# A change to a kernel

A Trainium2 kernel in raw Bass. Each change is traced through the code before it is run; then its result is given, and at the end why.

## The inputs

From the reference program:

~~~python
kernel_name = 'mk_decoder_preln_d1_seqx_r4_41ae4d'
~~~

The reference program's inputs, by name, type and shape:

~~~text
x: float32 [8, 512, 256]
ctx_1024: float32 [8, 64, 256]
mask_SxS2_ik1: int32 [512, 64]
L0_attn_w_q: float32 [16, 64, 256]
L0_attn_w_k: float32 [16, 64, 256]
L0_attn_w_v: float32 [16, 64, 256]
L0_attn_w_o: float32 [1024, 256]
L0_xattn_Wq: float32 [256, 256]
L0_xattn_bq: float32 [256]
L0_xattn_Wk: float32 [256, 256]
L0_xattn_bk: float32 [256]
L0_xattn_Wv: float32 [256, 256]
L0_xattn_bv: float32 [256]
L0_ffn_w1_w: float32 [1024, 256]
L0_ffn_w1_s: float32 [1024]
L0_ffn_w2_w: float32 [1024, 256]
L0_ffn_w2_s: float32 [1024]
L0_ffn_h1_w: float32 [1024, 1024]
L0_ffn_h1_s: float32 [1024]
L0_ffn_h2_w: float32 [1024, 1024]
L0_ffn_h2_s: float32 [1024]
L0_ffn_w3_w: float32 [256, 1024]
L0_ffn_w3_s: float32 [256]
~~~

## The kernel

This version passes the check below. Parts that the changes do not touch are left out, as marked.

~~~python
import concourse.bass as bass
from concourse import mybir
from contextlib import ExitStack
B, T, C, H = 8, 512, 256, 16
NT = 4
NEG = -1e30
EPS = 1e-5
NG, NP = B * H, B * H // 2
FIRST_BYTE = 16512
class Waits:
    def __init__(self, e):
        self.e, self.at = e, {}
    def wait_ge(self, sem, n):
        if n > self.at.get(sem.name, 0):
            self.at[sem.name] = n
            self.e.wait_ge(sem, n)
HEAD = {
    "PE": """
        idle.0 rows.0.0 rows.0.1 idle.1 v.0 k.0 q.0 k.1 v.1 v.2 S.0.3 S.0.2 S.0.1 q.1 v.3 S.1.3 S.1.2 k.2 T.0.2
        v.4 T.0.1 T.0.0 S.1.1 q.2 k.3 AV.0.0 AV.0.1 S.2.3 T.1.2 S.2.2 q.3 T.1.1 S.2.1 T.1.0 k.4 q.4 v.5 S.3.3
        S.3.2 AV.1.0 AV.1.1 T.2.0 T.2.2 v.6 v.7 T.2.1 S.3.1 AV.2.0 S.4.3 AV.2.1 O.1 T.3.2 S.4.2 T.3.0 S.4.1
        T.3.1 k.5 q.5 AV.3.0 AV.3.1 O.2 S.5.3 S.5.2 T.4.2 T.4.0 k.6 rows.1.0 T.4.1 S.5.1 AV.4.0 rows.1.1 q.6
# ... lines 23 to 53 left out
BATCH = {
# ... lines 55 to 100 left out
TAIL = {
    "PE": """
# ... lines 103 to 109 left out
        S.63.3 S.63.2 xv.0 xv.1 xf.0 xf.1 T.62.1 S.63.1 T.62.0 xc xs.0 AV.62.0 O.61 AV.62.1 T.63.0 T.63.2 xpt.0
        T.63.1 O.62 xo.0.0 xo.0.1 AV.63.0 AV.63.1 xv.2 xv.3 xt.0.1.0 xt.0.1.1 ft.2 O.63 O.64 g.0.0 u.0.0 g.0.1
        u.0.1 g.0.2 u.0.2 g.0.3 u.0.3 g.0.4 u.0.4 g.0.5 u.0.5 g.0.6 u.0.6 g.0.7 u.0.7 ft.3""",
    "ACT": """
        yo.52.0 e.53.1.0 e.53.0.1 yo.52.1 e.53.0.0 vh.56 ph.53.2.0 ph.53.2.1 e.54.3.0 kh.55 e.54.2.0 vh.57
# ... lines 115 to 134 left out
    "DVE": """
# ... lines 136 to 155 left out
        xvl.1 xr.0 ys.62.1 pl.63.0.0 pl.63.2.1 xpl.0 pl.63.0.1 pl.63.1.0 pl.63.1.1 xoa.0.0 os.62 fl.7 pl.63.2.0
        xoa.0.1 lsum.0.1 ys.63.0 fl.8 xva.2 ys.63.1 lnorm.0.1 xva.3 flag.2 fl.9 xtl.0.1.0 xtl.0.1.1 fl.10 fm.2
        fl.11 xvl.2 xvl.3 os.63 os.64 hm.0.0 hm.0.1 hl.0.0 hm.0.2 hl.0.1 hm.0.3 hl.0.2 hl.0.3 hm.0.4 fl.12
        hl.0.4 hm.0.5 lsum.1.0 flag.3 hl.0.5 fm.3 hm.0.6 hm.0.7 lnorm.1.0 hl.0.6 hl.0.7 fl.13 fl.14 fl.15 fl.16""",
    "POOL": """
        yl.51 n.53.3.1 n.53.2.0 n.53.3.0 n.53.2.1 lpow.0.0 yh.52 n.53.1.1 n.53.1.0 n.53.0.1 yl.52 n.53.0.0
        n.54.3.0 n.54.2.1 n.54.3.1 n.54.2.0 n.54.0.0 n.54.1.1 n.54.0.1 n.54.1.0 yh.53 yl.53 n.55.3.1 n.55.2.1
        n.55.3.0 n.55.0.1 n.55.1.0 n.55.1.1 n.55.0.0 yh.54 yl.54 n.55.2.0 n.56.2.1 n.56.3.1 n.56.3.0 n.56.2.0
        n.56.1.1 n.56.0.0 n.56.0.1 n.56.1.0 yh.55 yl.55 n.57.2.1 n.57.2.0 n.57.3.0 n.57.3.1 n.57.1.0 n.57.0.0
        n.57.0.1 yh.56 yl.56 n.57.1.1 n.58.3.0 n.58.2.0 n.58.3.1 n.58.2.1 n.58.0.0 n.58.1.0 yh.57 yl.57 n.58.0.1
        n.58.1.1 n.59.3.0 n.59.2.0 n.59.2.1 n.59.0.1 n.59.3.1 n.59.1.0 n.59.0.0 yh.58 yl.58 n.59.1.1 n.60.2.1
        n.60.3.0 n.60.2.0 n.60.3.1 n.60.0.0 n.60.1.1 n.60.0.1 n.60.1.0 yh.59 yl.59 n.61.3.1 n.61.2.0 n.61.2.1
        n.61.3.0 n.61.0.0 n.61.0.1 n.61.1.1 n.61.1.0 yh.60 yl.60 n.62.2.1 n.62.3.0 n.62.2.0 n.62.3.1 n.62.0.1
        n.62.1.0 n.62.0.0 n.62.1.1 yh.61 yl.61 n.63.2.1 pz n.63.3.1 n.63.3.0 n.63.2.0 n.63.1.1 n.63.0.1 n.63.0.0
        n.63.1.0 yh.62 yl.62 lpow.0.1 yh.63 yl.63 hh.0.0 hh.0.2 hh.0.4 lpow.1.0""",
    "SP": """
        xload.0 st.6 mb ld.0 ld.1 ld.2 ld.3 ld.6 ld.5 ld.4 ld.7 ld.8 ld.9 ld.10 ld.11 ld.13 ld.14 st.7 ld.12
        ld.15 xload.1 ld.16""",
}
def steps(text):
    return [(k, *map(int, a)) for k, *a in (t.split(".") for t in text.split())]
def batch(engine, c):
    out = []
    for t in BATCH[engine].split():
        kind, lag, *a = t.split(":")
        if kind in ("ls", "lc", "rs", "ln0", "ln2", "tt2", "rows", "rows_high", "rows_low"):
            n, end = c + int(lag), B
        else:
            n, end = 8 * c + 6 + int(lag), NP + (kind in ("O", "os"))
        if n < end:
            out.append((kind, n, *map(int, a)))
    return out
BY_BLOCK = 2
SUM_H = {3: "sumld", 5: "sums", 6: "sumst", 7: "sumlook"}
def later():
    ln = ("lsum", "lpow", "lnorm")
    def xs(b):
        return [(f"xs{k}", b) for k in range(1, 5)] + [("xe", b), ("xr", b)]
    def xt(b, which):
        return [(k, b, which, j) for k in ("xt", "xth", "xtl")[b >= BY_BLOCK:] for j in range(2)]
    def norm(b, which):
        return [(k, b, which) for k in ln] + [("tv" if which else "tt", b)] * (b >= BY_BLOCK)
    def xpt(b):
        return [("xpt", b), ("xph", b), ("xpl", b)]
    def xo(b):
        return [(k, b, tt) for k in ("xo", "xoa") for tt in range(2)] + [("xst", b)] + norm(b, 1)
    def also(b, at):
        n = b + 1
        out = []
        if n < B:
            first = 1 if b == 0 else 0
            if at == (("h", 0) if b == 0 else ("w", 7)):
                out += xt(n, 0)
            if at == ("h", first):
                out += [("xs", n), ("xsc", n), ("xd", n), ("xsr", n)]
            if at == ("h", 0):
                out.append(("xload2", n))
            if at == ("h", first + 1):
                out += xs(n)
            if at == ("h", first + 2):
                out += xpt(n)
            if at == ("h", first + 3):
                out += xo(n)
            if at == ("h", 6):
                out += xt(n, 1)
        if at == ("h", 7) and b + 2 < B:
            out += norm(b + 2, 0) + [("td", b + 2)]
            if b + 3 < B:
                out.append(("xload", b + 3))
        return out
    o = [("s3",), ("xload", 2)]
    o.insert(0, ("xst", 0))
    look = 0
    for b in range(B):
        if b == B - 1:
            o.append(("flag", 1))
        if b:
            for m in range(8):
                o += [(k, b, m) for k in ("g", "u", "silu", "hm")]
                if b == B - 1 and m == 2:
                    o += [("ft", 1), ("fm", 1)]
                if m:
                    o += [("hh", b, m - 1), ("hl", b, m - 1)]
                if b == B - 1 and m in (3, 5):
                    o.append(("w3", m // 2 - 1))
                if (b, m) == (1, 0):
                    o.append(("sumcp",))
                if b < 7 and m in (2, 5):
                    o.append(("sumld" if m == 2 else "sums", b))
                if b == B - 1 and m == 5:
                    o += [("src", 0, "11"), ("wld", 0)]
            o += [("hh", b, 7), ("hl", b, 7)] + also(b, ("w", 7))
        if b == B - 1:
            loads = [("src", 0, "21"), ("wld", 1), ("src", 0, "12"), ("src", 0, "22")] + [("wld", i) for i in range(2, 6)]
        for m in range(8):
            if (b, m) == (0, 0):
                o += [("h", 0, 0)] + also(0, ("h", 0)) + [("gelu", 0, 0), ("hst", 0, 0), ("big", 15)]
            elif (b, m) == (0, 1):
                o += [("h", 0, 1)] + also(0, ("h", 1)) + [("gelu", 0, 1), ("hst", 0, 1), ("big", 16)]
            elif (b, m) == (0, 3):
                o += [("h", 0, 3), ("ft", 0), ("fm", 0), ("gelu", 0, 3), ("hst", 0, 3)] + also(0, ("h", 3))
            else:
                o += [(k, b, m) for k in ("h", "gelu", "hst")] + also(b, ("h", m))
            if b == 0 and m == 2:
                o.append(("flag", 0))
            if 0 < b < 6 and m < 2:
                o.append(("look", 2 * b - 2 + m))
            if (0 < b < 6 and m == 0) or (b < 5 and m == 2):
                o.append(("lookld", look))
                look += 1
            if 1 <= b < 7 and m in (0, 5):
                o.append(("sumst" if m == 0 else "sumlook", b))
            if b in (0, 6) and m in SUM_H:
                o.append((SUM_H[m], b and 7))
            if b == B - 1:
                o.append(loads[m])
                if 1 < m < 6:
                    o += [(k, 0, 0, m - 2) for k in ("oh", "ol")]
                if m == 6:
                    o += [("tsum", 0, j, k) for j in range(3) for k in range(4)]
    o.append(("use", 1))
    o.append(("wld", 6))
    for p in range(B // 2):
        o += pair(p)
    return o
PRODUCTS = 7
QUARTER = {1: 0, 4: 1, 5: 2, 6: 3}
def pair(p):
    o = []
    last = p == B // 2 - 1
    def after(i, m):
        if i == 0:
            return [("s1", p, m)]
        if i == 1:
            return [("c11", p, m)]
        return [(("u2", "u3", "c21", "c22", "c12")[i - 2], p, m)]
    def split(q, m):
        return [("ge", p, q, m)] * (q > 0) + [("Gh", p, q, m), ("Gl", p, q, m)]
    for i in range(PRODUCTS):
        new = (p, i + 1) if i < PRODUCTS - 1 else (p + 1, 0)
        for m in range(4):
            o.append(("prod", p, i, m))
            if new[0] < B // 2:
                o += [("oh", *new, m), ("ol", *new, m)]
            if m:
                o += after(i, m - 1)
            if m > 1 and i in QUARTER:
                o += split(QUARTER[i], m - 2)
        o += after(i, 3)
# ... lines 305 to 310 left out
        if i == 2:
            o.append(("go", p, 0))
            if p == 0:
                o += [("xg", 0), ("xg", 1)]
        if 2 <= i <= 5 and not last:
            o.append(("src", p + 1, ("11", "12", "22", "21")[i - 2]))
        if i == 5:
            if not last:
                o += [("tsum", p + 1, j, k) for j in range(3) for k in range(4)]
            o += [("go", p, 1), ("of", 2 * p)]
            if not last:
                o.append(("xg", 2 * p + 2))
    o.append(("go", p, 2))
    if last:
        o += [("go", p, 3), ("of", 2 * p + 1)]
    return o
LOOP = range(6)
ORDER = {engine: steps(HEAD[engine]) + [i for c in LOOP for i in batch(engine, c)] + steps(TAIL[engine])
# ... lines 329 to 331 left out
def counted(engine, *kinds):
    seq = [i for i in ORDER[engine] if i[0] in kinds]
    return {i[1:] if len(kinds) == 1 else i: n + 1 for n, i in enumerate(seq)}
def program(nc, A, out):
    RMAX = bass.bass_isa.ReduceOp.max
    f32, f32r, i32 = mybir.dt.float32, mybir.dt.float32r, mybir.dt.int32
    ACT, ALU, AX = mybir.ActivationFunctionType, mybir.AluOpType, mybir.AxisListType
    root = ExitStack()
    x1_d = nc.dram_tensor("x1_scratch", (B, T, C), f32, kind="Internal").ap()
    x2_d = nc.dram_tensor("x2_scratch", (B, T, C), f32, kind="Internal").ap()
    xt_d = nc.dram_tensor("xt_scratch", (B, 4, 128, 256), f32, kind="Internal").ap()
    xa_d = nc.dram_tensor("xa_scratch", (B, 4, 128, 256), f32, kind="Internal").ap()
    ws_d = nc.dram_tensor("ws_scratch", (7, 128, 2048), f32, kind="Internal").ap()
    h_d = nc.dram_tensor("h_scratch", (B, 8, 128, T), f32, kind="Internal").ap()
# ... lines 346 to 349 left out
    def sem(name):
        return root.enter_context(nc.semaphore(name))
    def at(kb, name, shape, dt=f32):
        return nc.alloc_sbuf_tensor_at(name, shape, dt, offset=FIRST_BYTE + round(1024 * kb))
    psum = [root.enter_context(nc.psum_tensor(f"bank{i}", [128, 512], f32)) for i in range(8)]
# ... lines 355 to 364 left out
    L = 1.65625
    Wq = at(L, "Wq", [128, 2, 2, 1024], f32r)
    Wk = at(L + 16, "Wk", [128, 2, 2, 1024], f32r)
    Wv = at(L + 32, "Wv", [128, 2, 2, 1024], f32r)
    Vb = [at(L + k, f"V{i}", [128, NT, 4, 256], f32r) for i, k in enumerate((48, 148))]
    XTb = [at(L + 64 + 8 * i, f"XT{i}", [128, 2, 2, 512], f32r) for i in range(2)]
    xn = at(L + 80, "xn", [128, NT, 256])
    xb = [at(L + k, f"x{i}", [128, NT, 256]) for i, k in enumerate((88, 202, 84))]
    Kb = [at(L + k, f"K{i}", [128, 2, 512], f32r) for i, k in enumerate((92, 100))]
    Qb = [at(L + k, f"Q{i}", [128, 2, 512], f32r) for i, k in enumerate((96, 104))]
    Pb = [at(L + 108 + 10 * i, f"P{i}", [128, 2, 1280]) for i in range(2)]
    PT = at(L + 128, "PT", [128, 2, 2, 1280], f32r)
# ... lines 377 to 398 left out
    qf = [at(L + 88 + 2 * i, f"qf{i}", [128, 512]) for i in range(2)]
    xs = [at(L + k, f"xs{i}", [128, NT, 256]) for i, k in enumerate((84, 118))]
    xns = at(L + 80, "xns0", [128, NT, 256])
    vT = at(L + 100, "vT", [128, 4, 2, 256], f32r)
# ... lines 403 to 410 left out
    go = at(L + 122, "go", [128, 1024])
    hw = [at(L + k, f"hw{m}", [128, 2, 1024], f32r) for m, k in enumerate((148, 156, 128, 136, 164, 172, 180, 188))]
    Hb = [at(L + k, f"Hb{m}", [128, 2, 512], f32r) for m, k in enumerate((32, 36, 40, 48, 52, 56, 60, 144))]
    gt = [at(L + k, f"gt{i}", [128, 512]) for i, k in enumerate((46, 126, 196))]
    kbias = at(L + 200, "kbias", [128, 512])
    stC = at(L + 202, "stageC", [128, 1024])
    opb = [at(L + k, f"op{i}", [128, 4, 2, 512], f32r) for i, k in enumerate((0, 172))]
    srcb = [at(L + k, f"src{i}", [128, 4, 512]) for i, k in enumerate((64, 16, 24, 72, 80))]
    wset = [at(L + k, f"ws{i}", [128, 4, 4, 128], f32r) for i, k in enumerate((108, 198, 148, 156, 128, 136, 164))]
    sA = at(L + 188, "sA", [128, 4, 512])
    uB = at(L + 48, "uB", [128, 4, 512])
    G = [at(L + k, f"G{i}", [128, 2, 512], f32r) for i, k in enumerate((32, 36, 40, 44, 56, 60, 144, 122))]
    Gf = [at(L + k + 2, f"Gf{i}", [128, 512]) for i, k in enumerate((32, 36, 40, 44, 56, 60, 144, 122))]
    xg = [at(L + k, f"xg{i}", [128, NT, 256]) for i, k in enumerate((118, 88))]
    fout = [at(L + k, f"ft{i}", [128, 512]) for i, k in enumerate((126, 196))]
    s_const = sem("s_const")
    s_cld = [sem(f"s_cld{k}") for k in range(5)]
# ... lines 428 to 443 left out
    flat = lambda w, i: w[:, i, :, :].rearrange("p k f -> p (k f)")
    own = (slice(0, 64), slice(64, 128))
    OFF = {0: 0, 1: 512, 3: 896, 2: 1024}
    POFF = {3: 0, 2: 512, 1: 896, 0: 1152}
    S_COLS = {3: (0, 512), 2: (0, 384), 1: (0, 256), 0: (256, 384)}
    def part(w, i, c, a, b):
        return w[:, i, c, a:b] if c is not None else w[:, i, :, a:b]
# ... lines 451 to 453 left out
    for name, W, scale, c, a, b, k in (
# ... lines 455 to 458 left out
        src = A[name].rearrange("p (k f) -> p k f", k=2)
        src = src[:, :, a:b] if c is None else src[:, c, a:b]
        t = stage[k].rearrange("p (k f) -> p k f", k=2) if c is None else stage[k][:, 0:b - a]
        apieces.append((src, part(W, 0, c, a, b), part(W, 1, c, a, b), scale, t, k))
    for c in range(2):
        cs = slice(c * 1024, c * 1024 + 1024)
        apieces.append((A["wo"][:, cs], flat(Wo, 0)[:, cs], flat(Wo, 1)[:, cs], 1.0, stage[5 + c], 5 + c))
    again = {7: 3, 8: 5, 9: 6}
    K_W, Q_W, V_W, O_W = (1, 5), (2, 7), (3, 8), 10
    STAGED = {(0, 0): 2, (0, 1): 3, (1, 0): 8, (1, 1): 5}
    banks, earlier = {}, {}
    user, turn = [None] * 8, 0
    for item in ORDER["PE"]:
        if item[0] == "prod":
            use = (item[3],)
        elif item[0] == "go" and item[2] in (0, 2):
            use = (4, 5) if item[2] == 0 else (6, 7)
        elif item[0] in ("S", "T"):
            use, turn = (turn % 8, (turn + 1) % 8), turn + 2
        elif item[0] in ("rows", "k", "q", "v", "AV", "O", "xk", "xf", "xc", "xv", "xs", "xsr", "xpt", "xt", "xo", "ft", "g", "u", "h"):
            use, turn = (turn % 8,), turn + 1
        else:
            continue
        banks[item] = [psum[k] for k in use]
        earlier[item] = [user[k] for k in use if user[k] is not None]
        for j, k in enumerate(use):
            user[k] = (item, j)
    bank = {item: b[0] for item, b in banks.items()}
    def read_done(item, j):
# ... lines 488 to 509 left out
        if kind == "xv":
            return s_xvf, n + 1
        if kind == "xs" and n:
            return s_xsc, n
        if kind in ("xs", "xsr"):
# ... lines 515 to 523 left out
        if kind == "u":
            return s_h, 8 * n + a[1] + 1
        if kind == "ft":
            return s_flag, FLAGS.index(n) + 1
        if kind == "h":
# ... lines 529 to 534 left out
    def claim(w, item):
        for before, j in earlier[item]:
            w.wait_ge(*read_done(before, j))
        return banks[item]
    def keep_warm(e, out, n):
        for _ in range(n):
            e.transpose(out[:, 0:128], ident[:, :], ident[:, :])
    def xT_done(b):
        return 2 * b + 2
    def at_S(P, i):
        return 3 * P + 4 - max(i, 1)
    T_at, hi_at, plo_at = counted("PE", "T"), counted("ACT", "ph"), counted("DVE", "pl")
    max_at, exp_at, norm_at = counted("DVE", "m"), counted("ACT", "e"), counted("POOL", "n")
    def P_tile(P, i, a):
        return Pb[P % 2][:, a, POFF[i]:POFF[i] + 128 * (i + 1)]
    def PT_part(k, u, h):
        if u < 2:
            return PT[:, u, k, 0:1024].rearrange("p (b r) -> p b r", r=128)[:, :, 64 * h:64 * h + 64]
        return PT[:, :, k, 1024:1280].rearrange("p a (b r) -> p a b r", r=128)[:, :, :, 64 * h:64 * h + 64]
    def T_part(P, u, h):
        if u < 2:
            return banks["T", P, u][h][:, :].rearrange("p (b r) -> p b r", r=64)
        return banks["T", P, u][h][:, 0:256].rearrange("p (a b r) -> p a b r", a=2, r=64)
    def rows_from(b, j):
        if b < BY_BLOCK:
            return bank["rows", b, j][:, :]
        return xn[:, :, :].rearrange("p t c -> p (t c)").rearrange("p (a k t i) -> p k a t i", a=4, k=2, t=NT)[:, j]
    def rows_to(b, k, j):
        x = XTb[b % 2][:, k, j, :]
        return x if b < BY_BLOCK else x.rearrange("p (t a i) -> p a t i", t=NT, a=4)
    def pe_attention(e, w):
        def mm3(dst, whi, wlo, xhi, xlo, first, last):
            e.matmul(dst, whi, xhi, start=first, stop=False)
            e.matmul(dst, whi, xlo, start=False, stop=False)
            return e.matmul(dst, wlo, xhi, start=False, stop=last)
        def idle_work(k):
            w.wait_ge(s_const, 2)
            for n in range((24, 0)[k]):
                e.transpose(psum[3][:, 0:128], ident[:, :], ident[:, :])
            for n in range((20, 30)[k]):
                for a in range(2):
                    e.transpose(psum[2 + a][:, 128:192], ident[own[a], :], ident[own[a], own[a]])
        def rows(b, j):
            out, = claim(w, ("rows", b, j))
            w.wait_ge(s_const, 2)
            w.wait_ge(s_xnorm, b + 1)
            for t in range(NT):
                m = e.transpose(out[:, t * 128:t * 128 + 128], xn[:, t, j * 128:j * 128 + 128], ident[:, :])
            m.then_inc(s_xnT, 1)
        def project(P, kind):
            b, fs = P // 8, slice(P % 8 * 128, P % 8 * 128 + 128)
            W, X = (Wk if kind == "k" else Wq), XTb[b % 2]
            out, = claim(w, (kind, P))
            w.wait_ge(s_alo, (K_W if kind == "k" else Q_W)[P > 1])
            w.wait_ge(s_xlo, xT_done(b))
            for c in range(2):
                m = mm3(out[:, :], W[:, 0, c, fs], W[:, 1, c, fs], X[:, 0, c, :], X[:, 1, c, :], c == 0, c == 1)
            m.then_inc(s_qk, 1)
        def values(n):
            Hf, t = divmod(n, 4)
            b, hh = divmod(Hf, 2)
            X = XTb[b % 2]
            out, = claim(w, ("v", n))
            ts, fs = slice(t * 128, t * 128 + 128), slice(hh * 512, hh * 512 + 512)
            w.wait_ge(s_alo, V_W[hh])
            w.wait_ge(s_xlo, xT_done(b))
            for c in range(2):
                m = mm3(out[:, :], X[:, 0, c, ts], X[:, 1, c, ts], Wv[:, 0, c, fs], Wv[:, 1, c, fs], c == 0, c == 1)
            m.then_inc(s_v, 1)
        def scores(P, i0):
            Q, K = Qb[P % 2], Kb[P % 2]
            out = claim(w, ("S", P, i0))
            w.wait_ge(s_qklo, 2 * P + 2)
            for i in ((1, 0) if i0 == 1 else (i0,)):
                qs, at = slice(i * 128, i * 128 + 128), slice(*S_COLS[i])
                for k, (x, y) in enumerate(((0, 0), (0, 1), (1, 0))):
                    for a in range(2):
                        m = e.matmul(out[a][:, at], Q[own[a], x, qs], K[own[a], y, 0:128 * (i + 1)], start=k == 0,
                                     stop=k == 2)
            m.then_inc(s_S, 1)
        def transposes(P, u):
            out, col = claim(w, ("T", P, u)), 0
            for a in ((u,) if u < 2 else (0, 1)):
                for j in ((0, 1, 3) if u < 2 else (2,)):
                    for i in range(j, 4):
                        w.wait_ge(s_norm, norm_at[P, i, a])
                        for h in range(2):
                            m = e.transpose(out[h][:, col:col + 64], P_tile(P, i, a)[own[h], j * 128:j * 128 + 128],
                                            ident[own[h], own[h]])
                        col += 64
            m.then_inc(s_T, 1)
        def weighted(P, a):
            V = Vb[P // 4 % 2]
# ... lines 628 to 639 left out
        def out_product(L):
            Qr, tt = divmod(L - 1, 2)
            out, = claim(w, ("O", L))
            w.wait_ge(s_alo, O_W)
            w.wait_ge(s_ylo, 2 * Qr + 2)
            for t in (2 * tt, 2 * tt + 1):
                o, ts = out[:, t % 2 * 256:t % 2 * 256 + 256], slice(t * 128, t * 128 + 128)
                for i in range(2):
                    P = 2 * Qr + i
                    Y = Yb[P % 4]
                    m = mm3(o, Y[:, 0, ts], Y[:, 1, ts], Wo[:, 0, P % 8, :], Wo[:, 1, P % 8, :], i == 0, i == 1)
            m.then_inc(s_o, 1)
# ... lines 652 to 654 left out
        def copy(dst, src, scale=1.0):
            return e.activation(dst, src, ACT.Copy, scale=scale)
        def piece(j):
            src, hi, lo, scale, tile, k = apieces[j]
            w.wait_ge(s_ald[k], 32 if j in again else 16)
            copy(hi, tile, scale).then_inc(s_ahi, 1)
        def rows_high(b, j):
            w.wait_ge(s_xnT, 2 * b + j + 1)
            copy(rows_to(b, 0, j), rows_from(b, j)).then_inc(s_xhi, 1)
        def kq_high(P, kind):
            w.wait_ge(s_qk, 2 * P + 1 + (kind == "q"))
            w.wait_ge(s_S, 3 * (P - 1))
            copy((Kb if kind == "k" else Qb)[P % 2][:, 0, :], bank[kind, P][:, :]).then_inc(s_qkhi, 1)
        def v_high(n):
            Hf, t = divmod(n, 4)
            w.wait_ge(s_v, n + 1)
            w.wait_ge(s_av, 8 * (Hf - 1))
            v4 = Vb[Hf % 2][:, t, :, :].rearrange("p q (s d) -> p q s d", d=64)
            src = bank["v", n][:, :].rearrange("p (q a d) -> p q a d", q=4, a=2)
            copy(v4[:, :, 0:4:3, :], src).then_inc(s_vhi, 1)
        def y_other(P, a):
            g = 2 * P + a
            w.wait_ge(s_av, g + 1)
            w.wait_ge(s_y, g - 1)
            copy(ytmp[own[a], :], bank["AV", P, a][own[1 - a], :]).then_inc(s_ytmp, 1)
        def exp(P, i, a):
            p, st_, k = P_tile(P, i, a), stats[P % 4], 2 * (3 - i) + a
            w.wait_ge(s_max, max_at[P, i, a])
            e.activation(p, p, ACT.Exp, bias=st_[:, k:k + 1], scale=-1.0,
                         accum_out=st_[:, 8 + k:9 + k]).then_inc(s_exp, 1)
        def pt_high(P, u, h):
            w.wait_ge(s_T, T_at[P, u])
            w.wait_ge(s_av, 2 * P + (u - 1 if u < 2 else 0))
            copy(PT_part(0, u, h), T_part(P, u, h)).then_inc(s_pthi, 1)
        return {"wh": piece, "rows_high": rows_high, "kh": lambda P: kq_high(P, "k"), "qh": lambda P: kq_high(P, "q"),
                "vh": v_high, "yo": y_other, "e": exp, "ph": pt_high}
    def dve_attention(e, w):
        def minus(dst, a, b):
            return e.tensor_tensor(dst, a, b.bitcast(f32), ALU.subtract)
        def piece(j):
            src, hi, lo, scale, tile, k = apieces[j]
            w.wait_ge(s_ahi, j + 1)
            if scale != 1.0:
                m = e.scalar_tensor_tensor(lo, tile, scale, hi.bitcast(f32), ALU.mult, ALU.subtract)
            else:
                m = minus(lo, tile, hi)
            m.then_inc(s_alo, 1)
        def first_sums():
            w.wait_ge(s_x0, 16)
            for t in range(2):
                e.bn_stats(small[:, t, 0:6], xb[0][:, t, :])
        def ln_sums(b):
            w.wait_ge(s_xnorm, b)
            w.wait_ge(s_xld[b % 3], 16 * (b // 3 + 1))
            for t in range(0 if b else 2, NT):
                m = e.bn_stats(small[:, t, 0:6], xb[b % 3][:, t, :])
            m.then_inc(s_ln, 1)
        def ln_scale(b):
            w.wait_ge(s_ln, 3 * b + 1)
            for t in range(NT):
                m = e.bn_aggr(small[:, t, 6:8], small[:, t, 0:6])
            m.then_inc(s_ln, 1)
            w.wait_ge(s_ln, 3 * b + 2)
            e.tensor_scalar(small[:, :, 8:9], small[:, :, 7:8], EPS, None, ALU.add).then_inc(s_ln, 1)
        def ln_norm(b, t0):
            w.wait_ge(s_rstd, b + 1)
            w.wait_ge(s_xnT, 2 * min(b, BY_BLOCK))
            w.wait_ge(s_xlo, 2 * b)
            for t in (t0, t0 + 1):
                m = e.tensor_scalar(xn[:, t, :], xb[b % 3][:, t, :], small[:, t, 6:7], small[:, t, 8:9],
                                    ALU.subtract, ALU.mult)
            if t0:
                m.then_inc(s_xnorm, 1)
        def rows_low(b, j):
            w.wait_ge(s_xhi, 2 * b + j + 1)
            minus(rows_to(b, 1, j), rows_from(b, j), rows_to(b, 0, j)).then_inc(s_xlo, 1)
        def blocks(b, q):
            w.wait_ge(s_xnorm, b + 1)
            w.wait_ge(s_x1st[b % 2], 16 * (b // 2))
            x = xn[:, :, :].rearrange("p t (k q j) -> p q k t j", k=2, q=4)[:, q]
            y = xb[(b + 1) % 3][:, q, :].rearrange("p (k t j) -> p k t j", k=2, t=NT)
            e.transpose(y, x).then_inc(s_xnt, 1)
        def kq_low(P, kind):
            T1 = (Kb if kind == "k" else Qb)[P % 2]
            w.wait_ge(s_qkhi, 2 * P + 1 + (kind == "q"))
            minus(T1[:, 1, :], bank[kind, P][:, :], T1[:, 0, :]).then_inc(s_qklo, 1)
        def v_low(n):
            Hf, t = divmod(n, 4)
            w.wait_ge(s_vhi, n + 1)
            v4 = Vb[Hf % 2][:, t, :, :].rearrange("p q (s d) -> p q s d", d=64)
            src = bank["v", n][:, :].rearrange("p (q a d) -> p q a d", q=4, a=2)
            minus(v4[:, :, 1:3, :], src, v4[:, :, 0:4:3, :]).then_inc(s_vlo, 1)
        def y_sum(P, a):
            w.wait_ge(s_ytmp, 2 * P + a + 1)
            w.wait_ge(s_ylo, P)
            e.tensor_tensor(Yf[own[a], :], bank["AV", P, a][own[a], :], ytmp[own[a], :], ALU.add).then_inc(s_y, 1)
        def out_sum(L):
            Qr, tt = divmod(L - 1, 2)
            b = Qr // 4
            xt = xb[b % 3][:, 2 * tt:2 * tt + 2, :].rearrange("p t c -> p (t c)")
            w.wait_ge(s_o, L)
            w.wait_ge(s_xnorm, b + 1)
            if Qr % 4:
                w.wait_ge(s_xacc, L - 2)
            e.tensor_tensor(xt, xt, bank["O", L][:, :], ALU.add).then_inc(s_xacc, 1)
        def row_max(P, i, a):
            n, k = 128 * (i + 1), 2 * (3 - i) + a
            w.wait_ge(s_S, at_S(P, i))
            if P >= 2:
                for u in (a, 2):
                    w.wait_ge(s_T, T_at[P - 2, u])
            else:
                w.wait_ge(s_const, 5)
                w.wait_ge(s_alo, STAGED[P, a])
            e.tensor_tensor_reduce(P_tile(P, i, a), banks["S", P, max(i, 1)][a][:, slice(*S_COLS[i])], cmask[:, 512 - n:512], -1.0, 3.0e38,
                                   ALU.add, ALU.min, stats[P % 4][:, k:k + 1]).then_inc(s_max, 1)
        def recip(P, i0):
            st_, k = stats[P % 4], 0 if i0 == 2 else 4
            for i in (i0, i0 + 1):
                for a in range(2):
                    w.wait_ge(s_exp, exp_at[P, i, a])
            e.reciprocal(st_[:, 16 + k:20 + k], st_[:, 8 + k:12 + k]).then_inc(s_recip, 1)
        def pt_low(P, u, h):
            w.wait_ge(s_pthi, hi_at[P, u, h])
            minus(PT_part(1, u, h), T_part(P, u, h), PT_part(0, u, h)).then_inc(s_ptlo, 1)
# ... lines 780 to 783 left out
    def pool_attention(e, w):
        def rstd(b):
            w.wait_ge(s_ln, 3 * b + 3)
            w.wait_ge(s_const, 3)
            e.tensor_tensor(small[:, :, 8:9], small[:, :, 8:9], half[:, :].rearrange("p (t o) -> p t o", o=1),
                            ALU.pow).then_inc(s_rstd, 1)
        def normalise(P, i, a):
            p, k = P_tile(P, i, a), 16 + 2 * (3 - i) + a
            w.wait_ge(s_recip, 2 * P + 1 + (i < 2))
            e.tensor_scalar(p, p, stats[P % 4][:, k:k + 1], 1.0, ALU.mult, ALU.mult).then_inc(s_norm, 1)
        def y_high(P):
            w.wait_ge(s_y, 2 * P + 2)
            if P >= 4:
                w.wait_ge(s_o, 2 * ((P - 4) // 2) + 2)
            e.tensor_scalar(Yb[P % 4][:, 0, :], Yf[:, :], 1.0, 1.0, ALU.mult, ALU.mult).then_inc(s_yhi, 1)
        def y_low(P):
            Y = Yb[P % 4]
            w.wait_ge(s_yhi, P + 1)
            e.tensor_tensor(Y[:, 1, :], Yf[:, :], Y[:, 0, :].bitcast(f32), ALU.subtract).then_inc(s_ylo, 1)
        def constants():
            e.memset(ident[:, :], 0.0).then_inc(s_const, 1)
            w.wait_ge(s_const, 1)
            e.affine_select(out=ident[:, :], in_=ident[:, :], compare_op=ALU.not_equal, fill=1.0, base=0,
                            pattern=[[-1, 128]], channel_multiplier=1).then_inc(s_const, 1)
            e.memset(half[:, :], -0.5).then_inc(s_const, 1)
        def mask():
            e.memset(cmask[:, :], 0.0).then_inc(s_const, 1)
            w.wait_ge(s_const, 4)
            e.affine_select(out=cmask[:, 384:512], in_=cmask[:, 384:512], compare_op=ALU.is_ge, fill=NEG, base=0,
                            pattern=[[-1, 128]], channel_multiplier=1).then_inc(s_const, 1)
        def rows_high(b, j):
            w.wait_ge(s_xnld, 64 * (b - BY_BLOCK + 1))
            w.wait_ge(s_qk, 16 * (b - 1))
            w.wait_ge(s_v, 8 * (b - 1))
            e.tensor_scalar(rows_to(b, 0, j), rows_from(b, j), 1.0, 1.0, ALU.mult, ALU.mult).then_inc(s_xhi, 1)
        def rows_low(b, j):
            w.wait_ge(s_xhi, 2 * b + j + 1)
            e.tensor_tensor(rows_to(b, 1, j), rows_from(b, j), rows_to(b, 0, j).bitcast(f32), ALU.subtract).then_inc(s_xlo, 1)
        return {"rows_high": rows_high, "rows_low": rows_low, "con": constants, "con2": mask, "rs": rstd, "n": normalise, "yh": y_high, "yl": y_low}
    def sp_attention(e, w):
        def piece(j):
            src, hi, lo, scale, tile, k = apieces[j]
            if j in again:
                w.wait_ge(s_alo, again[j] + 1)
            e.dma_start(tile, src).then_inc(s_ald[k], 16)
# ... lines 829 to 849 left out
    LN = [i[1:] for i in ORDER["DVE"] if i[0] == "lsum"]
    XT = [i[1:3] for i in ORDER["DVE"] if i[0] == "xtl" and i[3] == 0]
# ... lines 852 to 871 left out
    s_sld, s_sst, s_ssum, s_slook = sem("s_sld"), sem("s_sst"), sem("s_ssum"), sem("s_slook")
    s_sand, s_wcp = sem("s_sand"), sem("s_wcp")
# ... lines 874 to 888 left out
    for src, dst, cs, k in ((ct, ctr, 0, 0), (ct, ctr, 1, 1), (A["xwk"], XWk, 0, 0), (A["xwq"], XWq, 0, 1),
                            (A["xwv"], XWv, 0, 0)):
# ... lines 891 to 905 left out
    def split_done(js):
        for j in js:
            yield s_lo2, j + 1
    def staged_done(js):
        for j in js:
            yield (s_big, j - 4) if j >= 5 else (s_lo2, j + 1)
# ... lines 912 to 917 left out
    SET = (0, 1, 2, 4, 6, 5, 3)
    add_at, ge_at = counted("DVE", "u2", "u3", "c21", "c22", "c12"), counted("ACT", "c11", "ge")
    def roles(p):
        r = {"11": 3, "12": 1, "22": 2, "21": 0, "T3": 4}
        for _ in range(p):
            r = {"11": r["11"], "12": r["T3"], "22": r["21"], "21": r["12"], "T3": r["22"]}
        return r
    def loads(p, role):
        at = roles(p)[role]
        n = sum(roles(q)[x] == at for q in range(p + 1) for x in ("11", "12", "22", "21"))
        return s_src[at], 16 * n
    def operand(p, i):
        r = roles(p)
        return srcb[r[("11", "21", "11", "T3", "21", "12", "22")[i]]]
    def made(p, i, k):
        if i in (0, 1, 6):
            return loads(p, ("11", "21")[i] if i < 2 else "22")
        return s_T2, 16 * p + 4 * {2: 2, 3: 0, 4: 3, 5: 1}[i] + k + 1
    def product_at(p, i, m):
        return 28 * p + 4 * i + m + 1
    def slot(p, q, m):
        return 4 * (q % 2) + m
    def slot_free(p, q):
        n = (4 * p + q - 2) // 2 + 1
        return (s_go, n) if q % 2 == 0 else (s_out, 2 * n)
    def ln_at(b, which):
        return 4 * LN.index((b, which))
    def moved(b):
        return s_xtd, 64 * (b - BY_BLOCK + 1)
    def xt_rows(b, which, j):
        if b < BY_BLOCK:
            return bank["xt", b, which, j][:, :]
        if which:
            return xtd[:, 512 * j:512 * j + 512]
        return xtd[:, :].rearrange("p (a k t i) -> p k a t i", a=4, k=2, t=NT)[:, j]
    def xt_parts(b, which, k, j):
        x = XTs[:, k, j, :]
        return x if b < BY_BLOCK or which else x.rearrange("p (t a i) -> p a t i", t=NT, a=4)
    def xt_at(b, which):
        return 2 * XT.index((b, which)) + 2
    POOL_HI = (0, 2, 4)
    FLAGS = (2, 3, 0, 1)
    LOOKED = {2: 4, 3: 8, 0: 12}
    def hhi_at(b, m):
        on = m in POOL_HI
        return s_hhi[0 if on else 1], (3 if on else 5) * b + len([i for i in range(m + 1) if (i in POOL_HI) == on])
    def pe_rest(e, w, steps):
        low = e.alloc_register("low_parts")
        def mm3(dst, whi, wlo, xhi, xlo, first, last):
            e.matmul(dst, whi, xhi, start=first, stop=False)
            e.matmul(dst, whi, xlo, start=False, stop=False)
            return e.matmul(dst, wlo, xhi, start=False, stop=last)
        def look_up(k):
            w.wait_ge(s_flag, FLAGS.index(k) + 1)
            e.reg_load(low, flags[0:1, 2 * k + 1:2 * k + 2].bitcast(i32))
        def scores_by_rows(b):
            out, = claim(w, ("xsr", b))
            w.wait_ge(s_xsc, b)
            for t in range(4):
                i = e.transpose(out[:, t * 128:t * 128 + 128], sT[:, t * 128:t * 128 + 128], ident[:, :])
            i.then_inc(s_xsT, 1)
        def hidden(out, src, m, ready, new=None, scores_of=0):
# ... lines 980 to 993 left out
        for item in ORDER["PE"]:
# ... lines 995 to 1108 left out
            elif kind == "h":
# ... lines 1110 to 1114 left out
                hidden(out, lambda i, c: Hb[c][:, i, :], m, lambda c: (s_hlo, 8 * b + c + 1),
                       {(0, 0): 3, (0, 4): 0}.get((b, m)), b + 1 if m == (2 if b == 0 else 1) and b + 1 < B else 0).then_inc(s_hid, 1)
            elif kind == "prod":
                p, i, m = a
# ... lines 1119 to 1129 left out
                with e.Else():
                    for k in range(4):
                        for part in range(2):
                            n = e.matmul(out[:, :], W[:, m, k, :], x[:, k, part, :], start=fresh and k == part == 0,
                                         stop=k == 3 and part == 1, skip_group_check=True)
                    n.then_inc(s_pr, 1)
            elif kind == "go":
# ... lines 1137 to 1140 left out
                w.wait_ge(s_w3lo, 2)
                rows = [slice(t * 128, t * 128 + 128) for t in range(NT)]
                k0, first = 4 * (q in (1, 2)), q in (0, 2)
                for j in range(2):
                    at = [out[j][:, 256 * t:256 * t + 256] for t in range(2)]
                    for c in range(4):
                        g = G[slot(p, q, c)]
                        for part in range(2):
                            w.wait_ge((s_Ghi, s_Glo)[part], 4 * (4 * p + q) + c + 1)
                            for t in range(2):
                                n = e.matmul(at[t], g[:, part, rows[2 * j + t]], w3[0][:, k0 + c, :],
                                             start=first and c == part == t == 0, stop=c == 3 and part == 1,
                                             skip_group_check=True)
                            if c == 3 and part == 0:
                                with e.If_ne(low, 0):
                                    for k in range(4):
# ... lines 1157 to 1163 left out
    def act_rest(e, w, steps):
        def copy(dst, src):
            return e.activation(dst, src, ACT.Copy)
        for item in ORDER["ACT"]:
# ... lines 1168 to 1249 left out
            elif kind == "silu":
# ... lines 1251 to 1263 left out
                e.activation(gt[n % 3][:, :], bank["g", b, m][:, :], ACT.Silu,
                             scale=s1c[:, 0, m:m + 1]).then_inc(s_silu, 1)
            elif kind == "hh" and a[1] not in POOL_HI:
                b, m = a
                n = 8 * b + m
# ... lines 1269 to 1326 left out
    def dve_rest(e, w, steps):
        def minus(dst, x, y):
            return e.tensor_tensor(dst, x, y.bitcast(f32), ALU.subtract)
        for item in ORDER["DVE"]:
# ... lines 1331 to 1370 left out
            elif kind == "lnorm":
# ... lines 1372 to 1374 left out
                w.wait_ge(s_x2T, min(2 * LN.index((b, which)), 4 * BY_BLOCK))
                if which and b >= BY_BLOCK:
                    w.wait_ge(s_xtt, 4 * (b - BY_BLOCK + 1))
                elif b > BY_BLOCK:
# ... lines 1379 to 1398 left out
            elif kind == "tv":
# ... lines 1400 to 1402 left out
                for r in range(4):
                    for q in range(4):
                        rs, qs = slice(32 * r, 32 * r + 32), slice(32 * q, 32 * q + 32)
                        x = xns[rs, :, :].rearrange("p t (k q j) -> p q k t j", k=2, q=4)[:, q]
                        y = xtd[qs, :].rearrange("p (k t r i) -> p r k t i", k=2, t=NT, r=4)[:, r]
# ... lines 1408 to 1497 left out
            elif kind == "hl":
# ... lines 1499 to 1501 left out
                minus(Hb[m][:, 1, :], g[:, :], Hb[m][:, 0, :]).then_inc(s_hlo, 1)
            elif kind == "flag":
                i = a[0]
                if i == 1:
                    w.wait_ge(s_rest, len(looks))
                    w.wait_ge(s_slook, 8)
                    r = rmax[1][:, 0:len(looks) + 8]
                else:
                    w.wait_ge(s_big, LOOKED[i])
                    r = rmax[0][:, 0:LOOKED[i]]
                e.tensor_reduce(flags[:, 2 * i:2 * i + 1], r, AX.X, ALU.max).then_inc(s_found, 1)
            elif kind == "fm":
                w.wait_ge(s_ft, FLAGS.index(a[0]) + 1)
                e.tensor_reduce(flags[0:1, 2 * a[0] + 1:2 * a[0] + 2], bank["ft", a[0]][0:1, 0:128], AX.X, ALU.max).then_inc(s_flag, 1)
            elif kind == "look":
                k = a[0]
# ... lines 1518 to 1522 left out
            elif kind == "w3":
                cs = slice(a[0] * 1024, a[0] * 1024 + 1024)
                w.wait_ge(s_w3hi, a[0] + 1)
                minus(w3f[1][:, cs], stage3[a[0]], w3f[0][:, cs]).then_inc(s_w3lo, 1)
            elif kind == "sumlook":
                j = a[0]
                bits = stC[:, :].bitcast(i32)
                w.wait_ge(s_sst, 16 * j + 16)
                e.tensor_scalar(bits, bits, 0xFFF, None, ALU.bitwise_and).then_inc(s_sand, 1)
                w.wait_ge(s_sand, j + 1)
                e.tensor_reduce(rmax[1][:, len(looks) + j:len(looks) + j + 1], bits, AX.X, ALU.max,
                                apply_absolute_value=True).then_inc(s_slook, 1)
            elif kind == "ol":
                p, i, k = a
# ... lines 1537 to 1581 left out
    def pool_rest(e, w, steps):
        for item in ORDER["POOL"]:
# ... lines 1584 to 1590 left out
            elif kind == "lpow":
                w.wait_ge(s_ln2, ln_at(*a) + 3)
                e.tensor_tensor(sm[:, :, 8:9], sm[:, :, 8:9], half[:, :].rearrange("p (t o) -> p t o", o=1),
                                ALU.pow).then_inc(s_rstd2, 1)
            elif kind == "hh" and a[1] in POOL_HI:
                b, m = a
                n = 8 * b + m
# ... lines 1598 to 1606 left out
                e.tensor_scalar(Hb[m][:, 0, :], gt[n % 3][:, :], 1.0, 1.0, ALU.mult, ALU.mult).then_inc(s_hhi[0], 1)
            elif kind == "sums":
                j = a[0]
                x = [stC[:, 256 * q:256 * q + 256] for q in range(4)]
# ... lines 1611 to 1617 left out
            elif kind == "tsum":
# ... lines 1619 to 1622 left out
                if j == 0:
                    w.wait_ge(*loads(p, "22"))
                    w.wait_ge(*loads(p, "12"))
                    if p:
                        w.wait_ge(s_olo, 28 * p)
# ... lines 1628 to 1630 left out
                else:
                    if j == 1:
                        w.wait_ge(*loads(p, "11"))
                    else:
                        w.wait_ge(s_olo, 28 * p + 4 * (j - 2) + k + 1)
                    w.wait_ge(s_T2, 16 * p + 4 * (j - 1) + k + 1)
                e.tensor_tensor(out, x, y, ALU.subtract).then_inc(s_T2, 1)
    def sp_rest(e, w):
        for item in ORDER["SP"]:
# ... lines 1640 to 1666 left out
            elif kind == "s3":
                w.wait_ge(s_T, T_P0)
                e.dma_start(s3b[:, :], A["s3"].broadcast_to([128, 256])).then_inc(s_cld[4], 16)
            elif kind == "xload2" and a[0]:
                b = a[0]
                w.wait_ge(s_ln2, ln_at(b - 1, 1) + 4)
# ... lines 1673 to 1688 left out
                w.wait_ge(s_xacc2, 2 * a[0] + 2)
                e.dma_start(x2_v[a[0]], xs[0][:, :, :]).then_inc(s_x2st, 16)
            elif kind == "hst":
                b, m = a
                n = 8 * b + m
                w.wait_ge(s_gelu, n + 1)
                e.dma_start(h_d[b, m], go_[n % 2]).then_inc(s_hst[n % 2], 16)
            elif kind == "lookld":
                k = a[0]
                if k == 0:
                    for s in staged_done((15,)):
                        w.wait_ge(*s)
                w.wait_ge(s_rest, k)
                e.dma_start(stA[:, :], looks[k]).then_inc(s_look, 16)
            elif kind == "w3":
                k = a[0]
                if k == 0:
                    w.wait_ge(s_rest, len(looks))
                else:
                    w.wait_ge(s_ln2, ln_at(B - 1, 1) + 4)
                    w.wait_ge(s_x2st, 16 * B)
                e.dma_start(stage3[k], A["w3"][:, k * 1024:k * 1024 + 1024]).then_inc(s_wl3[k], 16)
            elif kind == "sumld":
                j = a[0]
                m, cs = j // 2, slice(256 * (j % 2), 256 * (j % 2) + 256)
                if j == 0:
                    for s in staged_done((15,)):
                        w.wait_ge(*s)
                w.wait_ge(s_slook, j)
                for i in range(2):
                    e.dma_start(stC[:, 512 * i:512 * i + 512].rearrange("p (h f) -> p h f", h=2),
                                A["h2"][m + 4 * i].rearrange("p (h f) -> p h f", h=2)[:, :, cs]).then_inc(s_sld, 16)
            elif kind == "sumcp":
                for q, (m0, cs) in enumerate(((0, slice(0, 512)), (0, slice(512, 1024)), (4, slice(512, 1024)))):
                    e.dma_start(ws_d[(0, 1, 6)[q]].rearrange("p (m f) -> p m f", m=4),
                                A["h2"][m0:m0 + 4, :, cs].rearrange("m p f -> p m f")).then_inc(s_wcp, 16)
            elif kind == "sumst":
                j = a[0]
                m = j // 2
                cs = slice(512 * m + 256 * (j % 2), 512 * m + 256 * (j % 2) + 256)
                w.wait_ge(s_ssum, 4 * j + 4)
                e.dma_start(ws_d[2:6, :, cs].rearrange("s p f -> p s f"),
                            stC[:, :].rearrange("p (s f) -> p s f", s=4)).then_inc(s_sst, 16)
            elif kind == "wld":
                i = a[0]
                w.wait_ge(s_sst, 16 * 8)
                w.wait_ge(s_wcp, 48)
                if i < 2:
                    w.wait_ge(s_xo, 2 * B)
                    w.wait_ge(s_slook, 8)
                else:
                    w.wait_ge(s_hid, 8 * (B - 1) + i - 1)
                    if i > 2:
                        w.wait_ge(s_ws[i % 3], 16 * (i // 3))
                e.dma_start(wset[i][:, :, :, :].bitcast(f32).rearrange("p m k n -> p (m k n)"), ws_d[SET[i]]).then_inc(s_ws[i % 3], 16)
            elif kind == "src":
                p, r = a
                if p == 0:
                    if r != "11":
                        w.wait_ge(s_gu, 16 * B)
                    if r == "11":
                        w.wait_ge(s_w3lo, 2)
                else:
                    i = {"11": 2, "12": 3, "22": 4, "21": 5}[r]
                    w.wait_ge(s_olo, 28 * (p - 1) + 4 * i + 4)
                    w.wait_ge(s_T2, 16 * p)
                b, m0 = 2 * p + (r[1] == "2"), 4 * (r[0] == "2")
                w.wait_ge(s_hst[0], 64 * (b + 1))
                w.wait_ge(s_hst[1], 64 * (b + 1))
                sem_, _ = loads(p, r)
                e.dma_start(srcb[roles(p)[r]][:, :, :], h_d[b, m0:m0 + 4].rearrange("k p t -> p k t")).then_inc(sem_, 16)
            elif kind == "xg":
                b = a[0]
                if b == 0:
                    w.wait_ge(s_ln2, ln_at(B - 1, 0) + 4)
                elif b == 1:
                    w.wait_ge(s_xts, 16 * (B - BY_BLOCK))
                    w.wait_ge(s_xklo, 2)
                else:
                    for j in range(2):
                        w.wait_ge(s_final[2 * (b % 2) + j], 16 * (b // 2))
                w.wait_ge(s_x2st, 16 * (b + 1))
                e.dma_start(xg[b % 2][:, :, :], x2_v[b]).then_inc(s_xg[b % 2], 16)
            elif kind == "of":
                b = a[0]
                for j in range(2):
# ... lines 1775 to 1784 left out
        def _(e):
            w = Waits(e)
            sp_attention(e, w)
            sp_rest(e, w)
        @block.gpsimd
        def _(e):
            w = Waits(e)
            pool_rest(e, w, pool_attention(e, w))
        @block.scalar
        def _(e):
            w = Waits(e)
            act_rest(e, w, act_attention(e, w))
        @block.vector
        def _(e):
            w = Waits(e)
            dve_rest(e, w, dve_attention(e, w))
        @block.tensor
        def _(e):
            w = Waits(e)
            pe_rest(e, w, pe_attention(e, w))
    root.close()
def kernel(**inputs):
# ... lines 1807 to 1810 left out
    I = {k: np.asarray(v) for k, v in inputs.items()}
    def kt(w):
        o, i = w.shape
        return w.T.reshape(i // 128, 128, o).transpose(1, 0, 2).reshape(128, -1)
    def mkt(w):
        o, i = w.shape
        return w.T.reshape(i // 128, 128, o // 128, 128).transpose(2, 1, 0, 3).reshape(o // 128, 128, i)
    col = lambda v: v.reshape(-1, 128).T
    a = {
# ... lines 1820 to 1833 left out
        "h1": mkt(I["L0_ffn_h1_w"]),
        "h2": mkt(I["L0_ffn_h2_w"]),
        "w3": kt(I["L0_ffn_w3_w"]),
        "sc": np.stack([col(I[f"L0_ffn_{n}_s"]) for n in ("w1", "w2", "h1", "h2")], 1),
        "s3": I["L0_ffn_w3_s"].reshape(1, 256),
    }
    a = {k: np.ascontiguousarray(v) for k, v in a.items()}
    nc = _bacc.Bacc("TRN2", target_bir_lowering=False, num_devices=1)
    aps = {k: nc.dram_tensor(f"in_{k}", v.shape, _mybir.dt.from_np(v.dtype), kind="ExternalInput").ap()
           for k, v in a.items()}
    out = nc.dram_tensor("out_0", (B, T, C), _mybir.dt.float32, kind="ExternalOutput").ap()
# ... lines 1845 to 1848 left out
~~~

## The check

Each version is built for the chip and then run in the instruction-level simulator with its race detector on. The run must end, and the outputs must be finite and agree with the reference within bounds. A version can fail by a data race, a semaphore race, a deadlock, NaN or inf, wrong values, a read of memory that it has not written, or a refusal by the build. The simulator fills memory that was never written with NaN and refuses most reads of bytes that still belong to an earlier tile.

## Change 1, to the kernel above

~~~diff
--- before.py
+++ after.py
@@ -186,7 +186,7 @@
             out.append((kind, n, *map(int, a)))
     return out
 BY_BLOCK = 2
-SUM_H = {3: "sumld", 5: "sums", 6: "sumst", 7: "sumlook"}
+FIRST_SUM = {3: "sumld", 5: "sums", 6: "sumst", 7: "sumlook"}
 def later():
     ln = ("lsum", "lpow", "lnorm")
     def xs(b):
@@ -227,26 +227,22 @@
     o.insert(0, ("xst", 0))
     look = 0
     for b in range(B):
-        if b == B - 1:
-            o.append(("flag", 1))
         if b:
             for m in range(8):
                 o += [(k, b, m) for k in ("g", "u", "silu", "hm")]
-                if b == B - 1 and m == 2:
-                    o += [("ft", 1), ("fm", 1)]
                 if m:
                     o += [("hh", b, m - 1), ("hl", b, m - 1)]
                 if b == B - 1 and m in (3, 5):
                     o.append(("w3", m // 2 - 1))
-                if (b, m) == (1, 0):
-                    o.append(("sumcp",))
-                if b < 7 and m in (2, 5):
+                if b < 4 and m == 0:
+                    o.append(("sumcp", b - 1))
+                if m in (2, 5):
                     o.append(("sumld" if m == 2 else "sums", b))
                 if b == B - 1 and m == 5:
                     o += [("src", 0, "11"), ("wld", 0)]
             o += [("hh", b, 7), ("hl", b, 7)] + also(b, ("w", 7))
         if b == B - 1:
-            loads = [("src", 0, "21"), ("wld", 1), ("src", 0, "12"), ("src", 0, "22")] + [("wld", i) for i in range(2, 6)]
+            loads = [("src", 0, "21"), ("src", 0, "12"), ("wld", 1), ("src", 0, "22")] + [("wld", i) for i in range(2, 6)]
         for m in range(8):
             if (b, m) == (0, 0):
                 o += [("h", 0, 0)] + also(0, ("h", 0)) + [("gelu", 0, 0), ("hst", 0, 0), ("big", 15)]
@@ -263,10 +259,12 @@
             if (0 < b < 6 and m == 0) or (b < 5 and m == 2):
                 o.append(("lookld", look))
                 look += 1
-            if 1 <= b < 7 and m in (0, 5):
-                o.append(("sumst" if m == 0 else "sumlook", b))
-            if b in (0, 6) and m in SUM_H:
-                o.append((SUM_H[m], b and 7))
+            if b and m in (0, 5 if b < B - 1 else 1):
+                o.append(("sumlook" if m else "sumst", b))
+            if b == 0 and m in FIRST_SUM:
+                o.append((FIRST_SUM[m], 0))
+            if b == B - 1:
+                o += [("flag", 1)] * (m == 1) + [("ft", 1), ("fm", 1)] * (m == 3)
             if b == B - 1:
                 o.append(loads[m])
                 if 1 < m < 6:
@@ -1719,9 +1717,10 @@
                     e.dma_start(stC[:, 512 * i:512 * i + 512].rearrange("p (h f) -> p h f", h=2),
                                 A["h2"][m + 4 * i].rearrange("p (h f) -> p h f", h=2)[:, :, cs]).then_inc(s_sld, 16)
             elif kind == "sumcp":
-                for q, (m0, cs) in enumerate(((0, slice(0, 512)), (0, slice(512, 1024)), (4, slice(512, 1024)))):
-                    e.dma_start(ws_d[(0, 1, 6)[q]].rearrange("p (m f) -> p m f", m=4),
-                                A["h2"][m0:m0 + 4, :, cs].rearrange("m p f -> p m f")).then_inc(s_wcp, 16)
+                q = a[0]
+                m0, cs = ((0, slice(0, 512)), (0, slice(512, 1024)), (4, slice(512, 1024)))[q]
+                e.dma_start(ws_d[(0, 1, 6)[q]].rearrange("p (m f) -> p m f", m=4),
+                            A["h2"][m0:m0 + 4, :, cs].rearrange("m p f -> p m f")).then_inc(s_wcp, 16)
             elif kind == "sumst":
                 j = a[0]
                 m = j // 2
@@ -1731,13 +1730,14 @@
                             stC[:, :].rearrange("p (s f) -> p s f", s=4)).then_inc(s_sst, 16)
             elif kind == "wld":
                 i = a[0]
-                w.wait_ge(s_sst, 16 * 8)
                 w.wait_ge(s_wcp, 48)
                 if i < 2:
                     w.wait_ge(s_xo, 2 * B)
+                if i:
                     w.wait_ge(s_slook, 8)
                 else:
                     w.wait_ge(s_hid, 8 * (B - 1) + i - 1)
+                    w.wait_ge(s_sst, 16 * 8)
                     if i > 2:
                         w.wait_ge(s_ws[i % 3], 16 * (i // 3))
                 e.dma_start(wset[i][:, :, :, :].bitcast(f32).rearrange("p m k n -> p (m k n)"), ws_d[SET[i]]).then_inc(s_ws[i % 3], 16)
~~~

### Trace

1. Hunks, in order.
- `SUM_H` becomes `FIRST_SUM`, a rename of the table `{3: "sumld", 5: "sums", 6: "sumst", 7: "sumlook"}`.
- In `later()`, gate phase (g/u loop): `("flag", 1)` at the head of block 7 and `ft`/`fm` 1 at m == 2 go. `sumcp` becomes three items, `("sumcp", b - 1)` for b = 1, 2, 3. `sumld`/`sums` lose the `b < 7` test. `loads` swaps `("wld", 1)` with `("src", 0, "12")`.
- In the h phase: `sumst`/`sumlook` are now emitted for every b from 1 to 7. The table serves b == 0 only. `flag 1` moves to h m == 1 and `ft`/`fm` 1 to h m == 3 of block 7.
- `sumcp` in `sp_rest`: one DMA per item, to `ws_d` set 0, 1 or 6, on `s_wcp`.
- `wld` in `sp_rest`: the common `s_sst` wait goes, `if i:` is inserted before the `s_slook` wait, and `w.wait_ge(s_sst, 16 * 8)` is added under `else:`. Buffers: `wset`; semaphores: `s_sst`, `s_slook`, `s_hid`, `s_ws`.

2. Is the old name still used? The only printed uses of `SUM_H` were in `if b in (0, 6) and m in SUM_H` and the append under it, and both are replaced. Closed by `if b == 0 and m in FIRST_SUM:`.

3. How many of each sum item are produced?
- `sumld`: 0 at (0, h3), then j = b at gate m = 2 for b = 1..7, eight in all.
- `sums`: 0 at (0, h5), then gate m = 5 for b = 1..7, eight.
- `sumst`: 0 at (0, h6), then (b, h0) for b = 1..7, eight.
- `sumlook`: 0 at (0, h7), (b, h5) for b = 1..6, and (7, h1), eight.

Before, j = 7 ran as `sumld` at (6, h3), `sums` at (6, h5), `sumst` at (6, h6) and `sumlook` at (6, h7). So the whole chain for j = 7 moves from block 6 to block 7, and store 7 now sits at (7, h0). The counts agree with the constants 8 and 128.

4. Is `stC` reused too soon? `sumld` j waits `w.wait_ge(s_slook, j)`. For j = 1, look 0 is at (0, h7), ahead of (1, gate 2). For j = 4, look 3 is at (3, h5), ahead of (4, gate 2). For j = 7, look 6 is at (6, h5), ahead of (7, gate 2). `sumlook` j in turn waits `s_sst` at 16j + 16, after the store has read the buffer. The wait chain closes the reuse. The body of `sums` is partly left out.

5. `sumcp`: with q = 0, 1, 2 the target sets are 0, 1, 6 and the sources are the same three slices as before. Each adds 16 to `s_wcp`, 48 in total, and the last is at (3, gate 0), well before block 7. `w.wait_ge(s_wcp, 48)` needs all three full increments, so no partial count can meet it. Closed.

6. `flag 1` on the Vector queue waits `s_rest` at `len(looks)` and `s_slook` at 8. At (7, h1) the list gives `sumlook 7` first, then `flag 1`, since the `if b and m in ...` line precedes the flag line. Had it stayed at the head of block 7, it would have stood ahead of `sumlook 7` on its own queue. `ft`/`fm` follow at h3, and the use of the flag, `("use", 1)`, comes after the blocks. `earlier` and `banks` are recomputed from `ORDER["PE"]`, so the PSUM claim follows the new position; parts of `read_done` are left out, but its `ft` line keys on `FLAGS.index(n) + 1`, which is unchanged. No fault shows there.

7. `wld`, read as Python. The `else:` that used to match `if i < 2:` now matches the inserted `if i:`, because `if i:` stands at the same indentation and between them. The result is:
- i = 0: waits `s_wcp` 48, `s_xo` 16, then the else branch: `s_hid` at 8 * 7 + 0 - 1 = 55, then `s_sst` at 128.
- i = 1: `s_wcp`, `s_xo`, `s_slook` 8.
- i = 2..6: `s_wcp` and `s_slook` 8 only; the `s_hid` wait and, for i > 2, the `s_ws` wait are lost. `if i > 2` inside the else branch can never be true.

8. Where does `wld 0` stand? In block 7, gate m = 5, `o += [("src", 0, "11"), ("wld", 0)]`. The item `("sumst", 7)` is appended in the following h loop at m = 0. Both kinds are branches of `sp_rest`, which walks `ORDER["SP"]` one by one. The lines that merge `later()` into `ORDER` (329 to 331) are left out; the printed order of the list is what is followed here.

9. Can `wld 0` pass? `s_hid` 55 is met by the h products of blocks 0 to 6, which give 56. `s_sst` 128 needs eight stores of 16. Ahead of `wld 0` on the SP queue are `sumst` 0 at (0, h6) and `sumst` 1 to 6 at (1, h0) to (6, h0): seven stores, 112. The eighth, `sumst 7`, is issued by the same SP program after `wld 0`. `Waits.wait_ge` skips only when an equal or larger value has been waited for already; SP has made no earlier printed wait on `s_sst`, so the wait is emitted. In the printed code only the `sumst` branch increments `s_sst`, and it is on SP. SP therefore blocks at 112 of 128 on an increment that only it could issue.

10. Does anything else free it? `sumlook 7` on the Vector engine waits `s_sst` 128 too, so it stalls, then `flag 1` behind it on `s_slook` 8, and the matmul side waits on `s_flag` for `ft 1`. No engine other than SP issues the store. The Trainium skill's debugging page lists an unsatisfiable set of semaphore waits as a usual cause of a kernel-level hang; this is one.

11. Could the lost waits for i ≥ 2 show a race first? `wld 2` would write `wset[2]` at L + 148, which is `hw[0]`, without its own `s_hid` wait for the h product of block 7 that reads it. In the list `wld 2` stands at (7, h4), after `wld 0`. SP never gets there, so that overwrite is never issued. The two `src` loads that changed places with `wld 1` also lie behind the stall.

12. Does an earlier change fault before block 7? Blocks 0 to 6 gain only the split copies and lose the early j = 7 chain; steps 4 and 5 close both. Nothing before `wld 0` is left unordered by the printed diff.

13. Weighing: the self-blocked wait of step 9 holds on every schedule. The lost waits on the `wset` loads of step 11 are real in the text but lie behind it on the same queue. The forecast is that the run stops with SP waiting for `s_sst` 128 at `wld 0`, in block 7: a deadlock.

Verdict before the run: it deadlocks (chance of passing: 3 in 100).

### Result

The version deadlocked.

~~~text
DeadlockException: Deadlock detected!
simulate(): machine quiescent with 40 timeline(s) still parked — deadlock:
  core 0 I-1874: parked on SemWait { wait: SyncWait { sync_type: semaphore, id: 228, ant_name: Some("s_src2"), wait_mode: sem_ge_imm, wait_value: Some(16), wait_reg: None }, receive_overhead_ns: 8 }
  core 0 I-22413: parked on SemWait { wait: SyncWait { sync_type: semaphore, id: 215, ant_name: Some("s_found"), wait_mode: sem_ge_imm, wait_value: Some(4), wait_reg: None }, receive_overhead_ns: 29 }
~~~

## Trying a fix

Steps 7 to 9 found it: `else:` binds to `if i:`, so `wld 0` waits `s_sst` 128 ahead of `sumst 7`. SP then never issues `("src", 0, "22")` (`s_src2` 16) or that store, which `flag 1` needs (`s_found` 4). Nesting `if i:` under `if i < 2:` restores every branch.

~~~diff
--- before.py
+++ after.py
@@ -1734,6 +1734,6 @@
                 if i < 2:
                     w.wait_ge(s_xo, 2 * B)
-                if i:
-                    w.wait_ge(s_slook, 8)
+                    if i:
+                        w.wait_ge(s_slook, 8)
                 else:
                     w.wait_ge(s_hid, 8 * (B - 1) + i - 1)
~~~

`wld 0` then waits only `s_wcp` 48 and `s_xo` 16, and its set 0 comes from `sumcp`. `sumst 7` follows and reaches 128; `wld 1` gets `s_slook` 8 after `sumlook 7`; loads from 2 regain `s_hid` and `s_ws`. The risk is a left-out user of the bytes of `wset[0]` that the old `s_slook` wait also covered. `w3` and `src 11` stand ahead on SP, which makes that unlikely. Chance of passing: 87 in 100.

The patched version passed the check.

The run confirms that regrouping the branches clears the deadlock; the patched version was not run on a chip. It cures the fault and gives up none of the change. "loads from 2 regain `s_hid` and `s_ws`" is too wide: `if i > 2` gives the `s_ws` wait to loads 3 to 6 alone. The forecast's "unlikely" about other users of `wset[0]` rests on left-out lines.

## Why change 1 failed

The rule comes from the code: one queue cannot wait for an increment that only its own later instruction makes. In the passing kernel every `wld` waited for all eight stores, and that was safe because the eighth was emitted in block 6, ahead of them on SP. A chip would hang too, since the wait is unsatisfiable; the debugging page of the Trainium skill lists that cause.

The trace in hindsight. Step 9 decided it, and step 7 read the stolen `else:` correctly.

Step 10, "the matmul side waits on `s_flag` for `ft 1`", does not fit: `flag` increments `s_found`, and the message shows a wait for `s_found` 4; `s_flag` is raised later, by `fm`.

Step 11, "The two `src` loads that changed places with `wld 1`", is false: one did, `("src", 0, "12")`.

Step 8 rested on the left-out merge into `ORDER`; the deadlock is consistent with its order. Step 11's point, the lost `s_hid` wait for i ≥ 2, was not run alone; the patched version has that wait, because its `else:` covers i ≥ 2.

To carry over. When an `if` is inserted between an `if` and its `else`, recompute which index reaches each wait. When a producer also moves later on the same queue, count its increments ahead of every such wait.
